# A change to a kernel

A Trainium2 kernel in raw Bass. Each change is traced through the code before it is run; then its result is given, and at the end why.

## The inputs

From the reference program:

~~~python
kernel_name = 'mk_seq_preln_d1_jaxref_r2_746ca2'
~~~

The reference program's inputs, by name, type and shape:

~~~text
L0_attn_x: float32 [8, 1024, 512]
L0_attn_w_qkv: float32 [512, 1536]
L0_attn_wo: float32 [512, 512]
L0_attn_lambda_q1: float32 [32]
L0_attn_lambda_q2: float32 [32]
L0_attn_lambda_k1: float32 [32]
L0_attn_lambda_k2: float32 [32]
L0_attn_norm_w: float32 [16, 32]
L0_ffn_fast_b: float32 [16, 16]
L0_ffn_w_fc: float32 [2048, 512]
L0_ffn_w_proj: float32 [512, 2048]
L0_ffn_u: float32 [2048, 16]
L0_ffn_v: float32 [16, 512]
L0_ffn_gate: float32 []
~~~

## The kernel

This version passes the check below. Parts that the changes do not touch are left out, as marked.

~~~python
import numpy as np
import concourse.bass as bass
from concourse import mybir
from contextlib import ExitStack
F32 = mybir.dt.float32
FR = mybir.dt.float32r
BF16 = mybir.dt.bfloat16
I32 = mybir.dt.int32
ALU = mybir.AluOpType
ACT = mybir.ActivationFunctionType
AX = mybir.AxisListType
B, S, E, H, HD = 8, 1024, 512, 16, 32
HID, RANK = 2048, 16
NP = H // 2
# ... lines 15 to 18 left out
RING, NPB = 2, 4
NPAIR = B * NP
NSLOT = 16 * NPAIR
NC = 2 * B
NB2 = B * S // 512
TILES = (0, 4, 1, 5, 2, 6, 3, 7)
PIECES = {0: (0, 0, 6), 1: (0, 6, 12), 2: (1, 0, 8), 3: (1, 8, 12), 4: (2, 0, 6), 5: (2, 6, 12)}
STG = 8
# ... lines 27 to 29 left out
def n_add(P, j, t):
    return (2 * P + j) * 7 + max(t, 1)
# ... lines 32 to 44 left out
def build(nc, x, wqkv, wo, lq1, lq2, lk1, lk2, norm_w, fast_b, w_fc, w_proj, u, v, gate, out):
    x2d = nc.dram_tensor("x2_scratch", [B * S, E], F32, kind="Internal").ap()
    qsc = nc.dram_tensor("q_scratch", [2, 4, 8, 3, 16, S], F32, kind="Internal").ap()
    ksc = nc.dram_tensor("k_scratch", [2, 4, 8, 3, 16, S], F32, kind="Internal").ap()
    vsc = nc.dram_tensor("v_scratch", [2, NP, 128, 8, 64], F32, kind="Internal").ap()
    out_rows = out.rearrange("b s e -> (b s) e")
    with ExitStack() as top:
        ps = top.enter_context(nc.psum_tensor("ps", [128, 8, 512], F32))
        def sem(name):
            return top.enter_context(nc.semaphore(name))
        def sbuf(ctx, name, shape, dt=F32):
            return ctx.enter_context(nc.sbuf_tensor(name, shape, dt))
        ident = sbuf(top, "ident", [128, 128])
        small = sbuf(top, "small", [128, 64])
# ... lines 59 to 83 stand in the diff
        on = sbuf(g1, "on", [128, E])
        oth = sbuf(g1, "oth", [128, 4, 128], FR)
        otl = sbuf(g1, "otl", [128, 4, 128], FR)
# ... lines 87 to 94 left out
        rs = sbuf(g1, "rs", [128, 16])
        ln_t = sbuf(g1, "ln_t", [128, 24])
        nmx = sbuf(g1, "nmx", [128, 28])
# ... lines 98 to 147 stand in the diff
        s_stg = [sem(f"s_stg{k}") for k in range(2)]
        s_vsg = [sem(f"s_vsg{k}") for k in range(2)]
        s_ring = [sem(f"s_ring{k}") for k in range(RING)]
# ... lines 151 to 157 stand in the diff
        s_pool, s_cst, s_wh, s_wl, s_woh, s_wol, s_lame, s_lamv = (
            sem(n) for n in ("s_pool", "s_cst", "s_wh", "s_wl", "s_woh", "s_wol", "s_lame", "s_lamv"))
        s_lnv, s_lna = sem("s_lnv"), sem("s_lna")
        s_xt, s_xth, s_xtl, s_tile, s_qh, s_ql, s_qx, s_v, s_flv, s_flp = (
            sem(n) for n in ("s_xt", "s_xth", "s_xtl", "s_tile", "s_qh", "s_ql", "s_qx", "s_v", "s_flv", "s_flp"))
        s_sc, s_exp, s_add, s_pv, s_gpe, s_gdve = (
            sem(n) for n in ("s_sc", "s_exp", "s_add", "s_pv", "s_gpe", "s_gdve"))
# ... lines 165 to 170 stand in the diff
            sem(n) for n in ("s_yt", "s_yh", "s_yl", "s_zp", "s_za", "s_zv", "s_up", "s_rb", "s_sb", "s_hh", "s_hl",
                             "s_dn", "s_dfin", "s_fo", "s_res"))
        def stage(Q):
            return stp[:, Q % STG] if Q < 16 else stg[:, Q % 2]
        def stored(e, Q):
            if Q < 16:
                e.wait_ge(s_stp[Q % STG], 48 * (Q // STG + 1))
            else:
                e.wait_ge(s_stg[Q % 2], 48 * (Q // 2 - 7))
        wqk = wqkv.rearrange("(k p) n -> p k n", p=128)
        nwr = norm_w.rearrange("(p h) d -> h d p", h=2)
        wsrc = [w_fc[i * 512:(i + 1) * 512, :].rearrange("(t p) e -> p t e", p=128) for i in range(4)] + \
               [w_proj[i * 128:(i + 1) * 128, :] for i in range(4)]
# ... lines 184 to 195 stand in the diff
            e.memset(eps5, 1e-5).then_inc(s_pool, 1)
            e.memset(eps6, 1e-6).then_inc(s_pool, 1)
            e.wait_ge(s_pool, 4)
            e.affine_select(out=ident[:], in_=ident[:], compare_op=ALU.not_equal, fill=1.0, base=0,
                            pattern=[[-1, 128]], channel_multiplier=1).then_inc(s_pool, 1)
            e.affine_select(out=ind[:], in_=ind[:], compare_op=ALU.is_ge, fill=0.0, base=0, pattern=[[-16, 8]],
                            channel_multiplier=1).then_inc(s_pool, 1)
# ... lines 203 to 214 stand in the diff
                e.wait_ge(s_xt, 4 * C)
            e.dma_start(xin[:], x_chunk(C)).then_inc(s_x, 16)
        def sync_store_qk(e, b, c, i):
            m, Q = TILES[i], (2 * b + c) * 8 + i
            sc = (qsc if m < 4 else ksc)[b % 2, m % 4]
            e.wait_ge(s_qh, Q + 1)
            e.wait_ge(s_ql, Q + 1)
            if c == 0 and b >= 2:
                last = (b - 2) * NP + 2 * (m % 4)
# ... lines 224 to 228 left out
        def sync_store_v(e, b, c, st):
            t, V = 4 * c + st, (2 * b + c) * 4 + st
            e.wait_ge(s_v, V + 1)
            if b >= 2 and t in (0, 4):
                last = (b - 1) * NP - 1
# ... lines 234 to 268 left out
        def sync_shift(e, P):
# ... lines 270 to 274 left out
            for hh in range(2):
                for c in range(2):
                    row = 64 * hh + 48 + c
# ... lines 278 to 287 stand in the diff
            b, p = divmod(X, NP)
            if d == 13:
                if X:
                    e.wait_ge(s_x2, 16 * X)
                e.dma_start(xr[:], x[b].rearrange("(d g) e -> g d e", g=32)[4 * p:4 * p + 4]).then_inc(s_xr, 16)
            if d == 16:
                e.wait_ge(s_x2v, X + 1)
                rows = x2d[b * S:(b + 1) * S, :].rearrange("(d g) e -> g d e", g=32)[4 * p:4 * p + 4]
                e.dma_start(rows, xr[:]).then_inc(s_x2, 16)
        def sync_posts(e, P, d):
# ... lines 298 to 305 stand in the diff
            e.wait_ge(s_res, 4 * n + rt + 1)
            rows = n * 512 + rt * 128
            e.dma_start(out_rows[rows:rows + 128, :], fo[:, rt, :]).then_inc(s_out[rt], 16)
        def sync_program(e):
# ... lines 310 to 329 left out
            for P in range(NPAIR):
                w, more = P // 4, 3 * P + 24 < 24 * B
                for d in range(8):
# ... lines 333 to 338 left out
                    if d in (2, 7) and P + 1 < NPAIR:
                        sync_load_v(e, P + 1, d // 7)
# ... lines 341 to 366 stand in the diff
                        sync_out(e, n - 1, rt)
                    if n + 1 < NB2:
# ... lines 369 to 378 left out
        def tile_read(e, T):
            C, i = divmod(T, 12)
            if i < 8:
                e.wait_ge(s_ql, 8 * C + i + 1)
            else:
                e.wait_ge(s_v, 4 * C + i - 7)
# ... lines 385 to 439 left out
        def pe_score(e, P, k, c):
# ... lines 441 to 449 left out
            for hh in range(2):
                rows = slice(64 * hh, 64 * hh + ROWS)
                ins = e.matmul(ps[:, 2 * c + hh, :], kst[rows, r, j, t * 128:(t + 1) * 128],
                               qst[rows, r, j, c * 512:(c + 1) * 512], start=True, stop=True)
            ins.then_inc(s_sc, 1)
        def pe_pv(e, gg):
            P, k = divmod(gg, 16)
            j, t, r, sl = k // 8, k % 8, P % RING, gg % NPB
            e.wait_ge(s_exp, n_half(gg, 1))
            if k == 0:
                e.wait_ge(s_va[r], 16 * (P // RING + 1))
            if k == 4:
                e.wait_ge(s_vb[r], 16 * (P // RING + 1))
            if t == 0:
                if P:
                    e.wait_ge(s_pt, 2 * (P - 1) + j + 1)
                else:
                    e.wait_ge(s_xtl, 12)
                if j == 0:
                    e.wait_ge(s_xtl, turned(P))
                    if P >= 2:
                        e.wait_ge(s_otl, P - 1)
                elif P:
                    e.wait_ge(s_rmln, P)
            for hh in range(2):
                for c in range(2):
                    c4 = 2 * hh + c
                    ins = e.matmul(ps[32 * c4:32 * c4 + 32, 4 + j, :], vst[:, r, t, 32 * hh:32 * hh + 32],
                                   pr[:, sl, c, hh, :], start=(t == 0), stop=(t == 7), skip_group_check=True)
            ins.then_inc(s_pv, 1)
        def pe_sum(e, X, j):
            e.wait_ge(s_add, n_add(X, j, 7))
            if j == 0:
                e.wait_ge(s_rln, 2 * X)
                e.wait_ge(s_flv, 6 * min((X + 1) // NP + 1, B) - 1)
            else:
                e.wait_ge(s_rln, 2 * X + 1)
                if X >= 2:
                    e.wait_ge(s_x2v, X - 1)
            for hh in range(2):
                for c in range(2):
                    c4 = 2 * hh + c
                    t = e.matmul(ps[32 * c4:32 * c4 + 32, 7, :], ones[:], acc[:, j, (2 * c + hh) * 512:(2 * c + hh + 1) * 512],
                                 start=True, stop=True, skip_group_check=True)
            t.then_inc(s_sum, 1)
        def pe_post(e, X, d):
# ... lines 496 to 505 left out
            if d == 7:
# ... lines 507 to 511 left out
                for kk in range(4):
                    t = e.transpose(ps[:, 4, kk * 128:(kk + 1) * 128], on[:, kk * 128:(kk + 1) * 128], ident[:])
                t.then_inc(s_tr, 1)
# ... lines 515 to 522 stand in the diff
                    for i, (o_, w_) in enumerate(((oth, woh), (oth, wol), (otl, woh))):
                        t = e.matmul(ps[:, 7, :], o_[:, kk, :], w_[:, kk, :], start=(kk == 0 and i == 0),
# ... lines 525 to 527 left out
        def pe_posts(e, P, d):
            for a in range(3, 0, -1):
                pe_post(e, P - a, 8 * (a - 1) + d)
        def pe_up(e, n, i):
            bf, uu = n % 2, n * 16 + i
# ... lines 533 to 538 stand in the diff
            for k in range(4):
                for y_ in (yh, yl):
                    e.matmul(ps[:, bk, :], tT[:, k, i * 128:(i + 1) * 128], y_[:, bf, k, :], start=(m == 0), stop=False)
# ... lines 542 to 545 left out
            e.matmul(ps[:, bk, :], w2s[:, i * 128:(i + 1) * 128], zt[:, bf, :], start=False, stop=True) \
                .then_inc(s_up, 1)
# ... lines 548 to 553 stand in the diff
                for part, h_ in enumerate((hh_, hl_)):
                    t = e.matmul(ps[:, rt, :], h_[:, uu % 3, rt * 128:(rt + 1) * 128], tP[:, i, :],
# ... lines 556 to 560 left out
        def pe_turn_rows(e, n, k):
            bk = 6 + k % 2
            e.wait_ge(s_lnv, 16 * (2 * B + n + 1))
            if k >= 2:
                e.wait_ge(s_yl, 4 * n + k - 1)
            elif n:
# ... lines 567 to 617 stand in the diff
                pe_turn(e, 0, k, k)
            for T in range(24):
# ... lines 620 to 635 left out
            for P in range(NPAIR):
                q = P % NP
                for d in range(8):
# ... lines 639 to 645 left out
                    last = 3 * P + 24 >= 24 * B
# ... lines 647 to 652 left out
                    if d in PIECES and 3 * P + 24 < 24 * B:
                        a, n0, n1 = PIECES[d]
                        T = 24 + 3 * P + a
# ... lines 656 to 661 left out
                    if q == NP - 1 and P + 1 < NPAIR:
                        if d in (2, 3):
                            pe_flag(e, P // NP + 1, d - 2)
                        if d == 4:
                            flag = load_flag(e, P // NP + 1)
                    if turn_at(P, d):
# ... lines 668 to 701 stand in the diff
                    pe_up(e, n, i)
                    if i:
# ... lines 704 to 709 stand in the diff
                        if i == 14:
# ... lines 711 to 722 left out
        def act_tile(e, T, bk):
            C, i = divmod(T, 12)
            e.wait_ge(s_tile, T + 1)
            if i < 8:
                Q = C * 8 + i
# ... lines 728 to 764 left out
        def act_post(e, X, d, half):
            if not 0 <= X < NPAIR:
                return
            if d == 1 and half == 0:
                act_sum_ln(e, X, 1)
                act_sum_exp(e, X, 1)
            if d == 2 and half == 0:
                e.wait_ge(s_ot, X + 1)
                if X:
                    e.wait_ge(s_on, X)
                e.activation(sq[:], ot[:], ACT.Square).then_inc(s_osq, 1)
            if d == 4 and half == 0:
                e.wait_ge(s_rms, X + 1)
                e.activation(sq[:], ps[:, 5, :], ACT.Ln, bias=eps6, scale=1.0 / HD).then_inc(s_rmln, 1)
            if d == 4 and half == 1:
                e.wait_ge(s_rmln, X + 1)
                e.activation(sq[:], sq[:], ACT.Exp, scale=-0.5).then_inc(s_rmex, 1)
            if d == 7 and half == 1:
                e.wait_ge(s_tr, X + 1)
                if X:
                    e.wait_ge(s_owo, X)
                e.activation(oth[:], ps[:, 4, :].rearrange("p (k n) -> p k n", k=4), ACT.Copy).then_inc(s_oth, 1)
# ... lines 787 to 805 stand in the diff
                e.wait_ge(s_up, 16 * (n - 1))
            e.activation(yh[:, n % 2, k, :], ps[:, 6 + k % 2, :], ACT.Copy).then_inc(s_yh, 1)
# ... lines 808 to 815 left out
        def scalar_program(e):
# ... lines 817 to 826 left out
            for T in range(24):
# ... lines 828 to 833 left out
                if T == 20:
                    e.wait_ge(s_wo, 16)
# ... lines 836 to 844 stand in the diff
                    if P % 4 == 0 and d == 6 and w + 3 < NC:
# ... lines 846 to 849 left out
                    if d in (1, 3, 5) and more:
# ... lines 851 to 886 stand in the diff
                    uu = n * 16 + i
                    e.wait_ge(s_up, uu + 1)
# ... lines 889 to 930 left out
        def dve_ln_step(e, C, n):
            att = C < 2 * B
            xi, xo = (xin, xin) if att else (x2[:, C % 2], xn)
            st_, mv_, ln_, rs_ = (st6, mv, ln_t, rs) if att else (st62, mv2, ln2, rs2)
            if n == 0:
                if att:
                    e.wait_ge(s_x, 16 * (C + 1))
                else:
                    f = C - 2 * B
                    e.wait_ge(s_x2l[f % 2], 16 * (f // 2 + 1))
            if n < 4:
                dve_stats(e, C, n, xi, st_)
            elif n == 4:
                dve_gather(e, C, st_, mv_)
            elif n == 6:
                dve_newton(e, C, mv_, ln_, rs_)
            elif n > 6:
                if n == 7 and C > 2 * B:
                    e.wait_ge(s_yt, 4 * (C - 2 * B))
                dve_apply(e, C, n - 7, xi, xo, mv_, rs_)
# ... lines 951 to 953 left out
        def dve_low(e, T, bk):
            C, i = divmod(T, 12)
            if i < 8:
                Q = C * 8 + i
                e.wait_ge(s_qh, Q + 1)
                e.tensor_tensor(stage(Q)[:, 1, :], ps[:, bk, :], stage(Q)[:, 0, :], ALU.subtract).then_inc(s_ql, 1)
        def dve_bound(e, T):
            C, i = divmod(T, 12)
            if i < 8:
                Q, col = C * 8 + i, (C % 2) * 8 + TILES[i]
# ... lines 964 to 1021 left out
        def dve_post(e, X, d, half):
# ... lines 1023 to 1051 left out
        def dve_posts(e, P, d, half):
            for a in range(3, 0, -1):
                dve_post(e, P - a, 8 * (a - 1) + d, half)
        def dve_sum(e, X):
# ... lines 1056 to 1088 stand in the diff
            for hh in range(2):
                e.memset(kst[64 * hh + 32:64 * hh + 64, :, :, :].bitcast(F32), 1.0).then_inc(s_cst, 1)
# ... lines 1091 to 1097 stand in the diff
            for i in range(2):
                e.tensor_tensor(lam[:, 2 * i, :], lam[:, 2 * i, :], lam[:, 2 * i + 1, :], ALU.mult).then_inc(s_lamv, 1)
# ... lines 1100 to 1136 left out
            for P in range(NPAIR):
                w, q, more = P // 4, P % NP, 3 * P + 24 < 24 * B
                for d in range(8):
                    for half in range(2):
# ... lines 1141 to 1149 left out
                        if P % 4 < 2 and w + 3 < NC:
                            for n in (rest if P % 4 else steps).get((d, half), ()):
# ... lines 1152 to 1212 stand in the diff
                    uu = n * 16 + i
                    e.wait_ge(s_rb, uu + 1)
                    if uu >= 2:
                        e.wait_ge(s_hh, uu - 1)
                    e.tensor_tensor(sb2[:, uu % 2, :], rb[:, uu % 2, :], rb[:, uu % 2, :], ALU.mult).then_inc(s_sb, 1)
# ... lines 1218 to 1223 stand in the diff
                    if i in (1, 2) and n:
                        for rt in (2 * i - 2, 2 * i - 1):
# ... lines 1226 to 1241 left out
        def dve_low_rank(e, n):
            e.wait_ge(s_za, 2 * (n + 1))
            e.tensor_tensor(zt[64:96, n % 2, :], ps[64:96, 6, :], zq[64:96, :], ALU.subtract).then_inc(s_zv, 1)
            e.tensor_copy(zt[96:128, n % 2, :], ps[96:128, 6, :]).then_inc(s_zv, 1)
        def dve_finish(e, n, rt):
# ... lines 1247 to 1252 stand in the diff
            e.tensor_tensor(fo[:, rt, :], fo[:, rt, :], x2[:, n % 2, rt, :], ALU.add).then_inc(s_res, 1)
        with nc.Block() as block:
# ... lines 1255 to 1281 left out
~~~

## The check

Each version is built for the chip and then run in the instruction-level simulator with its race detector on. The run must end, and the outputs must be finite and agree with the reference within bounds. A version can fail by a data race, a semaphore race, a deadlock, NaN or inf, wrong values, a read of memory that it has not written, or a refusal by the build. The simulator fills memory that was never written with NaN and refuses most reads of bytes that still belong to an earlier tile.

## Change 1, to the kernel above

~~~diff
--- before.py
+++ after.py
@@ -59,25 +59,64 @@
         ind = sbuf(top, "ind", [128, 8])
         scf = sbuf(top, "scf", [128, 4, 16])
         scp = sbuf(top, "scp", [128, 4, 4])
+        scq = sbuf(top, "scq", [128, 4, 4])
         eps5, eps6, neglam, gatec = small[:, 0:1], small[:, 1:2], small[:, 2:3], small[:, 3:4]
         dt_ = small[:, 8:16]
         g1 = top.enter_context(ExitStack())
         with ExitStack() as al:
-            wf = sbuf(al, "wf", [128, 3, HID])
-            ta = sbuf(al, "ta", [128, 2, HID])
+            wf = sbuf(al, "wf", [128, 2, HID])
+            ta = sbuf(al, "ta", [128, HID])
+            tt = sbuf(al, "tt", [128, HID])
+            tT = sbuf(al, "tT", [128, 4, HID], FR)
+            tP = sbuf(al, "tP", [128, 16, E], FR)
+            us = sbuf(al, "us", [128, 16, RANK])
+            fba = sbuf(al, "fba", [128, 128])
+            vrep = sbuf(al, "vrep", [128, E])
+            mv2 = sbuf(al, "mv2", [128, 4, 2])
+            st62 = sbuf(al, "st62", [128, 4, 6])
+            rs2 = sbuf(al, "rs2", [128, 16])
+            ln2 = sbuf(al, "ln2", [128, 24])
+        with ExitStack() as al:
+            w2s = sbuf(al, "w2s", [128, HID], FR)
+            zt = sbuf(al, "zt", [128, 2, 512], FR)
+            zq = sbuf(al, "zq", [128, 512], FR)
+            prow = sbuf(al, "prow", [128, E])
+            hh_ = sbuf(al, "hh_", [128, 3, 512], FR)
+            vth = sbuf(al, "vth", [128, 4, 128], FR)
+            hl_ = sbuf(al, "hl_", [128, 3, 512], FR)
+            vtl = sbuf(al, "vtl", [128, 4, 128], FR)
         wqh = sbuf(g1, "wqh", [128, 4, 3 * E], FR)
         wql = sbuf(g1, "wql", [128, 4, 3 * E], FR)
-        woh = sbuf(g1, "woh", [128, 4, E], FR)
-        wol = sbuf(g1, "wol", [128, 4, E], FR)
+        xth = sbuf(g1, "xth", [128, 2, 4, 512], FR)
+        xtl = sbuf(g1, "xtl", [128, 2, 4, 512], FR)
+        xin = sbuf(g1, "xin", [128, 4, E])
+        stg = sbuf(g1, "stg", [128, 2, 2, 512], FR)
+        vsg = sbuf(g1, "vsg", [128, 2, E])
+        with ExitStack() as al:
+            x2 = sbuf(al, "x2", [128, 2, 4, E])
+            xn = sbuf(al, "xn", [128, 4, E])
+            rb = sbuf(al, "rb", [128, 2, 512])
+            ut = sbuf(al, "ut", [128, 2, 128])
+            dg = sbuf(al, "dg", [128, 4, 128])
+            on1 = sbuf(al, "on1", [128, 128])
+            sbuf(al, "gap", [128, 128])
+            yh = sbuf(al, "yh", [128, 2, 4, 512], FR)
+            yl = sbuf(al, "yl", [128, 2, 4, 512], FR)
+            with ExitStack() as al2:
+                fbm = sbuf(al2, "fbm", [128, 8, 128])
+            sb2 = sbuf(al, "sb2", [128, 2, 512])
+            fo = sbuf(al, "fo", [128, 4, E])
+        with ExitStack() as al:
+            wst = sbuf(al, "wst", [128, 4, 3 * E])
+        with ExitStack() as al:
+            stp = sbuf(al, "stp", [128, STG, 2, 512], FR)
+        pr = sbuf(g1, "pr", [128, NPB, 2, 2, 512])
+        acc = sbuf(g1, "acc", [128, 2, 2 * S])
         qst = sbuf(g1, "qst", [128, RING, 2, S], FR)
         kst = sbuf(g1, "kst", [128, RING, 2, S], FR)
         vst = sbuf(g1, "vst", [128, RING, 8, 64])
-        acc = sbuf(g1, "acc", [128, 2, 2 * S])
-        xin = sbuf(g1, "xin", [128, 4, E])
-        xth = sbuf(g1, "xth", [128, 2, 4, 512], FR)
-        xtl = sbuf(g1, "xtl", [128, 2, 4, 512], FR)
-        stg = sbuf(g1, "stg", [128, 2, 2, 512], FR)
-        vsg = sbuf(g1, "vsg", [128, 2, E])
+        woh = sbuf(g1, "woh", [128, 4, E], FR)
+        wol = sbuf(g1, "wol", [128, 4, E], FR)
         rl = sbuf(g1, "rl", [128, 2, E])
         ot = sbuf(g1, "ot", [128, E])
         sq = sbuf(g1, "sq", [128, E])
@@ -98,50 +137,7 @@
         nfl = sbuf(g1, "nfl", [8, 8])
         fl = sbuf(g1, "fl", [1, 1], I32)
         lam = on[:, 0:4 * HD].rearrange("p (a d) -> p a d", a=4)
-        with ExitStack() as al:
-            pr = sbuf(al, "pr", [128, NPB, 2, 2, 512])
-        with ExitStack() as al:
-            wst = sbuf(al, "wst", [128, 4, 3 * E])
-        with ExitStack() as al:
-            stp = sbuf(al, "stp", [128, STG, 2, 512], FR)
         wos = acc[:, 0, :].rearrange("p (k n) -> p k n", k=4)
-        g1.close()
-        g2 = top.enter_context(ExitStack())
-        with ExitStack() as al:
-            zt = sbuf(al, "zt", [128, 2, 512], FR)
-            zq = sbuf(al, "zq", [128, 512], FR)
-            rb = sbuf(al, "rb", [128, 2, 512])
-            sb2 = sbuf(al, "sb2", [128, 2, 512])
-            hh_ = sbuf(al, "hh_", [128, 3, 512], FR)
-            hl_ = sbuf(al, "hl_", [128, 3, 512], FR)
-            fo = sbuf(al, "fo", [128, 4, E])
-        sbuf(g2, "wf_place", [128, 3, HID])
-        sbuf(g2, "ta_place", [128, 2, HID])
-        tT = sbuf(g2, "tT", [128, 4, HID], FR)
-        tP = sbuf(g2, "tP", [128, 16, E], FR)
-        w2s = sbuf(g2, "w2s", [128, HID], FR)
-        vth = sbuf(g2, "vth", [128, 4, 128], FR)
-        vtl = sbuf(g2, "vtl", [128, 4, 128], FR)
-        prow = sbuf(g2, "prow", [128, E])
-        x2 = sbuf(g2, "x2", [128, 2, 4, E])
-        xn = sbuf(g2, "xn", [128, 4, E])
-        mv2 = sbuf(g2, "mv2", [128, 4, 2])
-        st62 = sbuf(g2, "st62", [128, 4, 6])
-        rs2 = sbuf(g2, "rs2", [128, 16])
-        ln2 = sbuf(g2, "ln2", [128, 24])
-        with ExitStack() as al:
-            tt = sbuf(al, "tt", [128, 2, HID])
-            us = sbuf(al, "us", [128, 16, RANK])
-            ut = sbuf(al, "ut", [128, 2, 128])
-            fba = sbuf(al, "fba", [128, 128])
-            fbm = sbuf(al, "fbm", [128, 8, 128])
-            vrep = sbuf(al, "vrep", [128, E])
-            w2t = sbuf(al, "w2t", [128, 512], FR)
-            dg = sbuf(al, "dg", [128, 4, 128])
-            on1 = sbuf(al, "on1", [128, 128])
-        with ExitStack() as al:
-            yh = sbuf(al, "yh", [128, 2, 4, 512], FR)
-            yl = sbuf(al, "yl", [128, 2, 4, 512], FR)
         s_small, s_x, s_wo, s_xr, s_x2 = (sem(n) for n in ("s_small", "s_x", "s_wo", "s_xr", "s_x2"))
         s_w = [sem(f"s_w{k}") for k in range(4)]
         s_stp = [sem(f"s_stp{k}") for k in range(STG)]
@@ -151,7 +147,7 @@
         s_shift = [sem(f"s_shift{k}") for k in range(RING)]
         s_va = [sem(f"s_va{k}") for k in range(RING)]
         s_vb = [sem(f"s_vb{k}") for k in range(RING)]
-        s_wf = [sem(f"s_wf{k}") for k in range(3)]
+        s_wf = [sem(f"s_wf{k}") for k in range(2)]
         s_u, s_fb = sem("s_u"), sem("s_fb")
         s_x2l = [sem(f"s_x2l{k}") for k in range(2)]
         s_out = [sem(f"s_out{k}") for k in range(4)]
@@ -165,6 +161,7 @@
         s_sum, s_rln, s_rex, s_pt, s_ot, s_osq, s_rms, s_rmln, s_rmex, s_on, s_tr, s_oth, s_otl, s_owo, s_x2v = (
             sem(n) for n in ("s_sum", "s_rln", "s_rex", "s_pt", "s_ot", "s_osq", "s_rms", "s_rmln", "s_rmex", "s_on",
                              "s_tr", "s_oth", "s_otl", "s_owo", "s_x2v"))
+        s_scl, s_lru = sem("s_scl"), sem("s_lru")
         s_abs, s_tern, s_ttr, s_tt, s_w2p, s_w2a, s_w2v, s_vta, s_vtv, s_prow = (
             sem(n) for n in ("s_abs", "s_tern", "s_ttr", "s_tt", "s_w2p", "s_w2a", "s_w2v", "s_vta", "s_vtv", "s_prow"))
         s_yt, s_yh, s_yl, s_zp, s_za, s_zv, s_up, s_rb, s_sb, s_hh, s_hl, s_dn, s_dfin, s_fo, s_res = (
@@ -184,12 +181,9 @@
         fb4 = fast_b.unsqueeze(1).broadcast_to([RANK, 4, RANK])
         def x_chunk(C):
             return x[C // 2, (C % 2) * 512:(C % 2) * 512 + 512, :].rearrange("(t p) e -> p t e", p=128)
-        def wf_parts(i):
-            if i < 4:
-                return [(scf, 4 * i + t, slice(t * 512, t * 512 + 512)) for t in range(4)]
-            return [(scp, i - 4, slice(0, 2048))]
-        def n_abs(i):
-            return 4 * (i + 1) if i < 4 else 16 + i - 3
+        def wf_part(i, a):
+            sc, col = (scf, 4 * i + a) if i < 4 else (scp, i - 4)
+            return sc, col, slice(a * 512, a * 512 + 512)
         def gpsimd_program(e):
             e.memset(ident[:], 0.0).then_inc(s_pool, 1)
             e.memset(ind[:], 1.0).then_inc(s_pool, 1)
@@ -203,12 +197,11 @@
             e.wait_ge(s_pool, 6)
             e.affine_select(out=ind[:], in_=ind[:], compare_op=ALU.is_ge, fill=0.0, base=15, pattern=[[16, 8]],
                             channel_multiplier=-1).then_inc(s_pool, 1)
-            e.wait_ge(s_owo, NPAIR)
-            e.wait_ge(s_x2v, NPAIR)
-            e.wait_ge(s_otl, NPAIR)
-            e.wait_ge(s_x2, 16 * NPAIR)
+            for r in range(2):
+                e.wait_ge(s_vsg[r], 16 * 2 * NC)
             e.memset(fba[:], 0.0).then_inc(s_pool, 1)
             e.memset(vrep[:], 0.0).then_inc(s_pool, 1)
+            e.wait_ge(s_sum, 2 * NPAIR)
             e.memset(on1[:], 1.0).then_inc(s_pool, 1)
         def sync_x(e, C):
             if C:
@@ -278,10 +271,22 @@
                     e.dma_start(qst[row:row + 1, r, :, :].bitcast(F32).rearrange("o j (st i) -> o (j st) i", i=128),
                                 mh[16 * hh:16 * hh + 16, c, :].bitcast(F32)).then_inc(s_shift[r], 16)
         def sync_weights(e, i):
-            if i >= 3:
-                e.wait_ge(s_tern, i - 2)
-            dst = wf[:, i % 3, :].rearrange("p (t e) -> p t e", t=4) if i < 4 else wf[:, i % 3, :]
-            e.dma_start(dst, wsrc[i]).then_inc(s_wf[i % 3], 16)
+            if i >= 2:
+                e.wait_ge(s_tern, 4 * (i - 1))
+            else:
+                e.wait_ge(s_tile, 24 * B)
+            dst = wf[:, i % 2, :].rearrange("p (t e) -> p t e", t=4) if i < 4 else wf[:, i % 2, :]
+            e.dma_start(dst, wsrc[i]).then_inc(s_wf[i % 2], 16)
+        def sync_low_rank(e):
+            for r in range(2):
+                e.wait_ge(s_vsg[r], 16 * 2 * NC)
+            e.dma_start(us[:], u.rearrange("(t p) r -> p t r", p=128)).then_inc(s_u, 16)
+            e.wait_ge(s_pool, 9)
+            for t8 in range(8):
+                e.dma_start(fba[16 * t8:16 * t8 + 16, :].rearrange("p (q c) -> p q c", q=4)[:, :, 0:16], fb4) \
+                    .then_inc(s_fb, 16)
+            for q4 in range(4):
+                e.dma_start(vrep[32 * q4:32 * q4 + 16, :], v).then_inc(s_fb, 16)
         def sync_post(e, X, d):
             if not 0 <= X < NPAIR:
                 return
@@ -298,8 +303,12 @@
             for a in range(3, 0, -1):
                 sync_post(e, P - a, 8 * (a - 1) + d)
         def sync_rows(e, n):
+            e.wait_ge(s_x2, 16 * NP * (n // 2 + 1))
             if n >= 2:
                 e.wait_ge(s_res, 4 * (n - 1))
+            else:
+                e.wait_ge(s_pv, NSLOT)
+                e.wait_ge(s_add, n_add(NPAIR - 1, 1, 7))
             e.dma_start(x2[:, n % 2, :, :], x2d[n * 512:(n + 1) * 512, :].rearrange("(t p) e -> p t e", p=128)) \
                 .then_inc(s_x2l[n % 2], 16)
         def sync_out(e, n, rt):
@@ -341,26 +350,20 @@
                     if d == 7 and P % 4 == 3 and w + 4 < NC:
                         sync_x(e, w + 4)
                     if d == 7 and P == NPAIR - NP - 1:
-                        e.wait_ge(s_tile, 24 * B)
-                        for i in range(3):
-                            sync_weights(e, i)
+                        sync_weights(e, 0)
+                        sync_weights(e, 1)
+                    if d == 1 and P == NPAIR - NP:
+                        sync_low_rank(e)
+                    if d == 7 and NPAIR - NP <= P < NPAIR - 2:
+                        sync_weights(e, P - (NPAIR - NP) + 2)
                     sync_posts(e, P, d)
-            for d in range(24):
-                sync_posts(e, NPAIR + d // 8, d % 8)
-            e.wait_ge(s_x2, 16 * NPAIR)
-            e.wait_ge(s_otl, NPAIR)
-            e.wait_ge(s_owo, NPAIR)
-            e.dma_start(us[:], u.rearrange("(t p) r -> p t r", p=128)).then_inc(s_u, 16)
+            sync_post(e, NPAIR - 3, 16)
+            sync_post(e, NPAIR - 2, 13)
             sync_rows(e, 0)
             sync_rows(e, 1)
-            e.wait_ge(s_pool, 10)
-            for t8 in range(8):
-                e.dma_start(fba[16 * t8:16 * t8 + 16, :].rearrange("p (q c) -> p q c", q=4)[:, :, 0:16], fb4) \
-                    .then_inc(s_fb, 16)
-            for q4 in range(4):
-                e.dma_start(vrep[32 * q4:32 * q4 + 16, :], v).then_inc(s_fb, 16)
-            for i in range(3, 8):
-                sync_weights(e, i)
+            sync_post(e, NPAIR - 2, 16)
+            sync_post(e, NPAIR - 1, 13)
+            sync_post(e, NPAIR - 1, 16)
             for n in range(NB2):
                 if n:
                     for rt in range(4):
@@ -515,8 +518,10 @@
             if d in (14, 15):
                 if d == 14:
                     e.wait_ge(s_otl, X + 1)
-                    e.wait_ge(s_rln, min(2 * X + 5, 2 * NPAIR))
+                    e.wait_ge(s_rln, 2 * X + 5 if X < NPAIR - 2 else 2 * NPAIR - (X == NPAIR - 2))
                     e.wait_ge(s_wol, 1)
+                    if X == NPAIR - 1:
+                        e.wait_ge(s_yl, 4)
                     if X:
                         e.wait_ge(s_x2v, X)
                 for kk in range(2 * d - 28, 2 * d - 26):
@@ -533,6 +538,11 @@
             bk = 4 + uu % 2
             if uu >= 2:
                 e.wait_ge(s_rb, uu - 1)
+            elif uu == 0:
+                e.wait_ge(s_otl, NPAIR)
+                e.wait_ge(s_w2v, 6)
+            else:
+                e.wait_ge(s_rmln, NPAIR)
             if i == 0:
                 e.wait_ge(s_yl, 4 * (n + 1))
             m = 0
@@ -548,6 +558,11 @@
         def pe_down(e, n, i):
             uu = n * 16 + i
             e.wait_ge(s_hl, uu + 1)
+            if uu == 0:
+                e.wait_ge(s_w2v, 6)
+                e.wait_ge(s_vtv, 2)
+                e.wait_ge(s_prow, 2)
+                e.wait_ge(s_tt, 32)
             for rt in range(4):
                 if i == 0 and n:
                     e.wait_ge(s_fo, 4 * (n - 1) + rt + 1)
@@ -567,51 +582,57 @@
                 e.wait_ge(s_zv, 2 * n)
                 e.wait_ge(s_za, 2 * n)
                 e.wait_ge(s_yl, 4 * n)
+            else:
+                e.wait_ge(s_tt, 32)
+                e.wait_ge(s_rln, 2 * NPAIR)
             for st in range(4):
                 t = e.transpose(ps[:, bk, st * 128:(st + 1) * 128], xn[:, st, k * 128:(k + 1) * 128], ident[:])
             t.then_inc(s_yt, 1)
         def pe_low_rank(e, n):
             e.wait_ge(s_yl, 4 * (n + 1))
+            if n == 0:
+                e.wait_ge(s_vtv, 2)
             i = 0
             for k in range(4):
                 for y_ in (yh, yl):
                     t = e.matmul(ps[:, 6, :], vth[:, k, :], y_[:, n % 2, k, :], start=(i == 0), stop=(i == 7))
                     i += 1
             t.then_inc(s_zp, 1)
-        def pe_ternary(e, i):
-            e.wait_ge(s_tern, i + 1)
-            for m in range(4):
-                u4 = 4 * i + m
-                bk = u4 % 8
-                if u4 >= 8:
-                    e.wait_ge(s_tt, u4 - 7)
-                if i == 5 and m == 0:
-                    e.wait_ge(s_vtv, 2)
-                for k in range(4):
-                    t = e.transpose(ps[:, bk, k * 128:(k + 1) * 128],
-                                    tt[:, i % 2, (4 * m + k) * 128:(4 * m + k + 1) * 128], ident[:])
-                t.then_inc(s_ttr, 1)
-        def pe_low_rank_weights(e):
-            e.wait_ge(s_tt, 20)
+        def pe_ternary(e, i, m):
+            u4 = 4 * i + m
+            e.wait_ge(s_tern, u4 + 1)
+            if u4:
+                e.wait_ge(s_tt, u4)
+            else:
+                tile_read(e, 24 * B - 1)
+            for k in range(4):
+                t = e.transpose(ps[:, 6, k * 128:(k + 1) * 128], tt[:, (4 * m + k) * 128:(4 * m + k + 1) * 128], ident[:])
+            t.then_inc(s_ttr, 1)
+        def pe_low_rank_factors(e):
+            e.wait_ge(s_exp, 2 * NSLOT)
             e.wait_ge(s_w2v, 1)
             for g in range(2):
                 t = e.transpose(ps[:, 1, g * 128:(g + 1) * 128], us[:, 8 * g:8 * g + 8, :].rearrange("p t r -> p (t r)"),
                                 ident[:])
             t.then_inc(s_w2p, 1)
-            e.wait_ge(s_w2v, 2)
-            for n in range(4):
-                bk = 2 + n % 2
-                if n >= 2:
-                    e.wait_ge(s_w2v, 3 + n - 2)
-                for t4 in range(4):
-                    i = 4 * n + t4
-                    t = e.matmul(ps[:, bk, t4 * 128:(t4 + 1) * 128], fbm[:, i % 8, :], ut[:, i // 8, :], start=True,
-                                 stop=True)
-                t.then_inc(s_w2p, 1)
             e.wait_ge(s_fb, 16 * 12)
             for k in range(4):
-                t = e.transpose(ps[:, 4, k * 128:(k + 1) * 128], vrep[:, k * 128:(k + 1) * 128], ident[:])
+                t = e.transpose(ps[:, 0, k * 128:(k + 1) * 128], vrep[:, k * 128:(k + 1) * 128], ident[:])
             t.then_inc(s_w2p, 1)
+        def pe_low_rank_weights(e, n):
+            bk = 2 + n % 2
+            e.wait_ge(s_w2v, 2 if n < 2 else n + 1)
+            for t4 in range(4):
+                i = 4 * n + t4
+                t = e.matmul(ps[:, bk, t4 * 128:(t4 + 1) * 128], fbm[:, i % 8, :], ut[:, i // 8, :], start=True,
+                             stop=True)
+            t.then_inc(s_w2p, 1)
+        def pe_row_scales(e):
+            e.wait_ge(s_pool, 10)
+            e.wait_ge(s_prow, 1)
+            e.wait_ge(s_w2v, 2)
+            e.matmul(ps[:, 1, :], on1[:], dg[:].rearrange("p a n -> p (a n)"), start=True, stop=True) \
+                .then_inc(s_w2p, 1)
         def tensor_program(e):
             e.wait_ge(s_pool, 7)
             for k in range(4):
@@ -668,34 +689,34 @@
                         e.wait_ge(s_pt, 2 * P + (1 if d == 6 else 0))
                         pe_turn(e, *turn_at(P, d))
                     pe_posts(e, P, d)
+                    if last and d >= 6:
+                        pe_ternary(e, P - (NPAIR - NP), d - 6)
+                    if last and d < 2 and P > NPAIR - NP:
+                        pe_ternary(e, P - (NPAIR - NP) - 1, d + 2)
                     if d == 5 and P + 1 < NPAIR:
                         pe_shift(e, flag, P + 1)
                     pe_score(e, P, k + 1, 1)
                     if gg + 2 < NSLOT:
                         pe_score(e, (gg + 2) // 16, (gg + 2) % 16, 0)
-            for d in range(24):
-                if d == 0:
-                    pe_pv(e, NSLOT - 3)
-                    pe_pv(e, NSLOT - 2)
-                if d == 1:
-                    pe_pv(e, NSLOT - 1)
-                    pe_sum(e, NPAIR - 1, 1)
-                pe_posts(e, NPAIR + d // 8, d % 8)
-            e.wait_ge(s_x2v, NPAIR)
-            e.wait_ge(s_rmln, NPAIR)
-            e.wait_ge(s_pt, 2 * NPAIR)
-            for i in range(5):
-                pe_ternary(e, i)
-            pe_low_rank_weights(e)
-            for i in range(5, 8):
-                pe_ternary(e, i)
-            e.wait_ge(s_tt, 32)
-            e.wait_ge(s_prow, 1)
-            e.matmul(ps[:, 0, :], on1[:], dg[:].rearrange("p a n -> p (a n)"), start=True, stop=True) \
-                .then_inc(s_w2p, 1)
-            e.wait_ge(s_prow, 2)
+            pe_pv(e, NSLOT - 3)
+            pe_pv(e, NSLOT - 2)
+            pe_ternary(e, 7, 2)
+            pe_pv(e, NSLOT - 1)
+            pe_ternary(e, 7, 3)
+            pe_post(e, NPAIR - 2, 14)
+            pe_post(e, NPAIR - 2, 15)
+            pe_low_rank_factors(e)
+            e.wait_ge(s_x2v, NPAIR - 1)
+            pe_sum(e, NPAIR - 1, 1)
+            pe_low_rank_weights(e, 0)
+            pe_low_rank_weights(e, 1)
+            pe_row_scales(e)
+            pe_post(e, NPAIR - 1, 3)
+            pe_low_rank_weights(e, 2)
+            pe_low_rank_weights(e, 3)
             for k in range(4):
                 pe_turn_rows(e, 0, k)
+            pe_post(e, NPAIR - 1, 7)
             pe_low_rank(e, 0)
             for n in range(NB2):
                 for i in range(16):
@@ -704,6 +725,9 @@
                         pe_down(e, n, i - 1)
                     elif n:
                         pe_down(e, n - 1, 15)
+                    if n == 0 and i == 1:
+                        pe_post(e, NPAIR - 1, 14)
+                        pe_post(e, NPAIR - 1, 15)
                     if n + 1 < NB2:
                         if 10 <= i < 14:
                             pe_turn_rows(e, n + 1, i - 10)
@@ -787,19 +811,23 @@
         def act_posts(e, P, d, half):
             for a in range(3, 0, -1):
                 act_post(e, P - a, 8 * (a - 1) + d, half)
-        def act_magnitudes(e, i):
-            e.wait_ge(s_wf[i % 3], 16 * (i // 3 + 1))
-            if i >= 2:
-                e.wait_ge(s_tern, i - 1)
-            for sc, col, cs in wf_parts(i):
-                e.activation(ta[:, i % 2, cs], wf[:, i % 3, cs], ACT.Abs, accum_out=sc[:, 3, col:col + 1]) \
-                    .then_inc(s_abs, 1)
-        def act_ternary(e, i):
-            for m in range(4):
-                u4 = 4 * i + m
-                e.wait_ge(s_ttr, u4 + 1)
-                dst = tT[:, :, u4 * 128:(u4 + 1) * 128] if i < 4 else tP[:, 4 * m:4 * m + 4, (i - 4) * 128:(i - 3) * 128]
-                e.activation(dst, ps[:, u4 % 8, :].rearrange("p (k n) -> p k n", k=4), ACT.Copy).then_inc(s_tt, 1)
+        def act_magnitudes(e, i, a):
+            e.wait_ge(s_wf[i % 2], 16 * (i // 2 + 1))
+            if i:
+                e.wait_ge(s_tern, 4 * i)
+            cs = wf_part(i, a)[2]
+            total = scf[:, 3, 4 * i + a:4 * i + a + 1] if i < 4 else scq[:, i - 4, a:a + 1]
+            e.activation(ta[:, cs], wf[:, i % 2, cs], ACT.Abs, accum_out=total).then_inc(s_abs, 1)
+        def act_ternary(e, i, m):
+            u4 = 4 * i + m
+            e.wait_ge(s_ttr, u4 + 1)
+            if u4 == 0:
+                e.wait_ge(s_xtl, 4 * NC)
+            if u4 == 16:
+                stored(e, 8 * NC - 1)
+                stored(e, 8 * NC - 2)
+            dst = tT[:, :, u4 * 128:(u4 + 1) * 128] if i < 4 else tP[:, 4 * m:4 * m + 4, (i - 4) * 128:(i - 3) * 128]
+            e.activation(dst, ps[:, 6, :].rearrange("p (k n) -> p k n", k=4), ACT.Copy).then_inc(s_tt, 1)
         def act_turn_rows(e, n, k):
             e.wait_ge(s_yt, 4 * n + k + 1)
             if n >= 2 and k == 0:
@@ -836,9 +864,12 @@
                     e.activation(woh[:], wos, ACT.Copy).then_inc(s_woh, 1)
             for P in range(NPAIR):
                 w, more = P // 4, 3 * P + 24 < 24 * B
+                tile = P - (NPAIR - NP)
                 for d in range(8):
                     k = 2 * d
                     act_exp(e, P, k, 0)
+                    if d in (0, 3) and tile >= 0:
+                        act_magnitudes(e, tile, 2 if d else 0)
                     if d == 5:
                         act_sum_ln(e, P, 0)
                         act_sum_exp(e, P, 0)
@@ -851,36 +882,34 @@
                         act_tile(e, 24 + 3 * P + d // 2, 6)
                     if turn_at(P, d):
                         act_turn(e, *turn_at(P, d))
+                    if d in (2, 3) and tile >= 0:
+                        act_magnitudes(e, tile, 2 * d - 3)
                     act_posts(e, P, d, 1)
+                    if d >= 6 and tile >= 0:
+                        act_ternary(e, tile, d - 6)
+                    if d < 2 and tile >= 1:
+                        act_ternary(e, tile - 1, d + 2)
                     act_exp(e, P, k + 1, 1)
-            e.wait_ge(s_tile, 24 * B)
-            for i in range(2):
-                act_magnitudes(e, i)
-            for d in range(24):
-                for half in range(2):
-                    act_posts(e, NPAIR + d // 8, d % 8, half)
-            e.wait_ge(s_x2, 16 * NPAIR)
-            for i in range(5):
-                if i + 2 < 8:
-                    act_magnitudes(e, i + 2)
-                act_ternary(e, i)
-            for n in range(4):
-                e.wait_ge(s_w2p, n + 2)
-                if n:
-                    e.wait_ge(s_w2v, 2 + n)
-                e.activation(w2t[:], ps[:, 2 + n % 2, :], ACT.Copy).then_inc(s_w2a, 1)
-            e.wait_ge(s_w2p, 6)
-            vps = ps[:, 4, :].rearrange("p (k n) -> p k n", k=4)
+            act_ternary(e, 7, 2)
+            act_ternary(e, 7, 3)
+            act_post(e, NPAIR - 1, 1, 0)
+            e.wait_ge(s_w2p, 2)
+            e.wait_ge(s_tern, 32)
+            e.wait_ge(s_ttr, 32)
+            vps = ps[:, 0, :].rearrange("p (k n) -> p k n", k=4)
             e.activation(vth[:, :, 0:96], vps[:, :, 0:96], ACT.Copy)
             e.activation(vtl[:, :, 96:128], vps[:, :, 96:128], ACT.Copy).then_inc(s_vta, 1)
-            for i in range(5, 8):
-                if i + 2 < 8:
-                    act_magnitudes(e, i + 2)
-                act_ternary(e, i)
+            for n in range(4):
+                e.wait_ge(s_w2p, (3, 4, 6, 7)[n])
+                e.activation(w2s[:, n * 512:(n + 1) * 512], ps[:, 2 + n % 2, :], ACT.Copy).then_inc(s_w2a, 1)
+                if n == 1:
+                    act_post(e, NPAIR - 1, 2, 0)
+            act_post(e, NPAIR - 1, 4, 0)
+            act_post(e, NPAIR - 1, 4, 1)
             act_ln(e, 2 * B, mv2, ln2, rs2)
-            e.wait_ge(s_prow, 2)
             for k in range(4):
                 act_turn_rows(e, 0, k)
+            act_post(e, NPAIR - 1, 7, 1)
             act_low_rank(e, 0)
             for n in range(NB2):
                 for i in range(16):
@@ -1056,33 +1085,49 @@
             e.wait_ge(s_rex, 2 * X + 1)
             e.wait_ge(s_pv, 16 * X + 8)
             e.tensor_tensor(rl[:, 0, :], ps[:, 4, :], rl[:, 0, :], ALU.mult).then_inc(s_pt, 1)
-        def dve_ternary(e, i):
-            fc, bf = i < 4, i % 2
+        def n_scale(i):
+            return 7 * i + max(i - 4, 0)
+        def dve_ternary_scale(e, i):
+            fc, c = i < 4, n_scale(i)
             sc, c0, n = (scf, 4 * i, 4) if fc else (scp, i - 4, 1)
             cols = slice(c0, c0 + n)
-            e.wait_ge(s_abs, n_abs(i))
-            c = dve_count[0]
+            e.wait_ge(s_abs, 4 * i + 4)
+            if not fc:
+                e.tensor_reduce(scp[:, 3, cols], scq[:, i - 4, :], AX.X, ALU.add).then_inc(s_scl, 1)
+                c += 1
+                e.wait_ge(s_scl, c)
             e.tensor_scalar(sc[:, 0, cols], sc[:, 3, cols], 1.0 / (512 if fc else 2048), 1e-5, ALU.mult, ALU.max) \
-                .then_inc(s_cst, 1)
-            e.wait_ge(s_cst, c + 1)
-            e.tensor_scalar(sc[:, 1, cols], sc[:, 0, cols], 0.5, None, ALU.mult).then_inc(s_cst, 1)
-            e.tensor_scalar(sc[:, 2, cols], sc[:, 0, cols], -0.5, None, ALU.mult).then_inc(s_cst, 1)
-            e.wait_ge(s_cst, c + 3)
-            parts = wf_parts(i)
-            for _, col, cs in parts:
-                e.tensor_scalar(ta[:, bf, cs], wf[:, i % 3, cs], sc[:, 2, col:col + 1], None, ALU.is_lt) \
-                    .then_inc(s_cst, 1)
-            if i >= 2:
-                e.wait_ge(s_ttr, 4 * (i - 1))
-            for a, (_, col, cs) in enumerate(parts):
-                e.wait_ge(s_cst, c + 4 + a)
-                ins = e.scalar_tensor_tensor(out=tt[:, bf, cs], in0=wf[:, i % 3, cs], scalar=sc[:, 1, col:col + 1],
-                                             in1=ta[:, bf, cs], op0=ALU.is_gt, op1=ALU.subtract)
-            ins.then_inc(s_tern, 1)
-            dve_count[0] += 3 + len(parts)
-        dve_count = [0]
+                .then_inc(s_scl, 1)
+            e.wait_ge(s_scl, c + 1)
+            e.tensor_scalar(sc[:, 1, cols], sc[:, 0, cols], 0.5, None, ALU.mult).then_inc(s_scl, 1)
+            e.tensor_scalar(sc[:, 2, cols], sc[:, 0, cols], -0.5, None, ALU.mult).then_inc(s_scl, 1)
+            e.wait_ge(s_scl, c + 3)
+            for a in range(4):
+                _, col, cs = wf_part(i, a)
+                e.tensor_scalar(ta[:, cs], wf[:, i % 2, cs], sc[:, 2, col:col + 1], None, ALU.is_lt).then_inc(s_scl, 1)
+        def dve_ternary(e, i, a):
+            sc, col, cs = wf_part(i, a)
+            if i:
+                e.wait_ge(s_ttr, 4 * i)
+            e.wait_ge(s_scl, n_scale(i + 1) - 3 + a)
+            e.scalar_tensor_tensor(out=tt[:, cs], in0=wf[:, i % 2, cs], scalar=sc[:, 1, col:col + 1], in1=ta[:, cs],
+                                   op0=ALU.is_gt, op1=ALU.subtract).then_inc(s_tern, 1)
+        def dve_low_rank_u(e):
+            e.wait_ge(s_scl, n_scale(4))
+            e.reciprocal(scf[:, 1, :], scf[:, 0, :]).then_inc(s_lru, 1)
+            e.wait_ge(s_lru, 1)
+            e.wait_ge(s_small, 16 * 9)
+            e.tensor_scalar(scf[:, 2, :], scf[:, 1, :], gatec, None, ALU.mult).then_inc(s_lru, 1)
+            e.wait_ge(s_lru, 2)
+            e.wait_ge(s_u, 16)
+            for t in range(16):
+                ins = e.tensor_scalar(us[:, t, :], us[:, t, :], scf[:, 2, t:t + 1], None, ALU.mult)
+            ins.then_inc(s_w2v, 1)
+        def dve_low_rank_weights(e, n):
+            e.wait_ge(s_w2a, n + 1)
+            rw, cols = slice(32, 64), slice(n * 512, (n + 1) * 512)
+            e.tensor_tensor(w2s[rw, cols], ps[rw, 2 + n % 2, :], w2s[rw, cols], ALU.subtract).then_inc(s_w2v, 1)
         def vector_program(e):
-            dve_count[0] = 0
             e.memset(blk[:], 0.0).then_inc(s_cst, 1)
             e.memset(ones[:], 1.0).then_inc(s_cst, 1)
             e.memset(mx[:], 0.0).then_inc(s_cst, 1)
@@ -1091,7 +1136,6 @@
             e.wait_ge(s_cst, 1)
             for i in range(4):
                 e.memset(blk[32 * i:32 * i + 32, 32 * i:32 * i + 32], 1.0).then_inc(s_cst, 1)
-            dve_count[0] = 9
             for n in range(5):
                 dve_ln_step(e, 0, n)
             e.wait_ge(s_small, 16 * 9)
@@ -1152,61 +1196,49 @@
                                 dve_ln_step(e, w + 3, n)
                         if q == NP - 1 and P + 1 < NPAIR and (d, half) in ((1, 1), (2, 1), (3, 1)):
                             dve_flag(e, P // NP + 1, d - 1)
+                        tile = P - (NPAIR - NP)
+                        if tile >= 0 and (d, half) == (4, 0):
+                            dve_ternary_scale(e, tile)
+                        if tile >= 0 and (d, half) in ((5, 1), (6, 0)):
+                            for a in range(2):
+                                dve_ternary(e, tile, 2 * (d - 5) + a)
+                        if tile == 6 and (d, half) == (0, 0):
+                            dve_low_rank_u(e)
                         dve_add(e, P, 2 * d + half)
                         if q == NP - 1 and P + 1 < NPAIR and (d, half) == (4, 0):
                             flag = load_flag(e, P // NP + 1)
                         if P + 1 < NPAIR and (d, half) == (5, 0):
                             dve_shift(e, flag, P + 1)
-            for d in range(24):
-                for half in range(2):
-                    dve_posts(e, NPAIR + d // 8, d % 8, half)
-            e.wait_ge(s_x2, 16 * NPAIR)
-            for i in range(5):
-                dve_ternary(e, i)
-            c = dve_count[0]
-            e.reciprocal(scf[:, 1, :], scf[:, 0, :]).then_inc(s_cst, 1)
-            e.wait_ge(s_cst, c + 1)
-            e.wait_ge(s_small, 16 * 9)
-            e.tensor_scalar(scf[:, 2, :], scf[:, 1, :], gatec, None, ALU.mult).then_inc(s_cst, 1)
-            e.wait_ge(s_cst, c + 2)
-            dve_count[0] += 2
-            e.wait_ge(s_u, 16)
-            for t in range(16):
-                ins = e.tensor_scalar(us[:, t, :], us[:, t, :], scf[:, 2, t:t + 1], None, ALU.mult)
-            ins.then_inc(s_w2v, 1)
+            dve_post(e, NPAIR - 2, 16, 0)
             e.wait_ge(s_fb, 16 * 12)
+            e.wait_ge(s_pv, NSLOT)
             for t8 in range(8):
                 e.tensor_scalar(fbm[:, t8, :], fba[:], ind[:, t8:t8 + 1], None, ALU.mult)
             e.wait_ge(s_w2p, 1)
+            e.wait_ge(s_sum, 2 * NPAIR)
             e.tensor_copy(ut[:].rearrange("p g n -> p (g n)"), ps[:, 1, 0:256]).then_inc(s_w2v, 1)
-            for n in range(4):
-                e.wait_ge(s_w2a, n + 1)
-                for q4 in range(4):
-                    rw = slice(32 * q4, 32 * q4 + 32)
-                    cols = slice(n * 512, (n + 1) * 512)
-                    if q4 == 1:
-                        ins = e.tensor_tensor(w2s[rw, cols], ps[rw, 2 + n % 2, :], w2t[rw, :], ALU.subtract)
-                    else:
-                        ins = e.tensor_copy(w2s[rw, cols], ps[rw, 2 + n % 2, :])
-                ins.then_inc(s_w2v, 1)
-            e.wait_ge(s_vta, 1)
-            low = slice(96, 128)
-            e.tensor_tensor(vth[:, :, low], ps[:, 4, :].rearrange("p (k n) -> p k n", k=4)[:, :, low], vtl[:, :, low],
-                            ALU.subtract).then_inc(s_vtv, 2)
-            for i in range(5, 8):
-                dve_ternary(e, i)
-            for n in range(5):
-                dve_ln_step(e, 2 * B, n)
             for n in range(4):
                 ins = e.tensor_scalar(dg[:, n, :], ident[:], scp[:, 0, n:n + 1], None, ALU.mult)
             ins.then_inc(s_prow, 1)
+            dve_post(e, NPAIR - 1, 1, 0)
+            e.wait_ge(s_vta, 1)
+            low = slice(96, 128)
+            e.tensor_tensor(vth[:, :, low], ps[:, 0, :].rearrange("p (k n) -> p k n", k=4)[:, :, low], vtl[:, :, low],
+                            ALU.subtract).then_inc(s_vtv, 2)
+            dve_low_rank_weights(e, 0)
+            dve_low_rank_weights(e, 1)
+            e.wait_ge(s_w2p, 5)
+            e.tensor_copy(prow[:], ps[:, 1, :]).then_inc(s_prow, 1)
+            for n in range(5):
+                dve_ln_step(e, 2 * B, n)
+            dve_low_rank_weights(e, 2)
+            dve_low_rank_weights(e, 3)
+            dve_post(e, NPAIR - 1, 4, 1)
             for n in range(6, 11):
                 dve_ln_step(e, 2 * B, n)
-            e.wait_ge(s_w2p, 7)
-            e.tensor_copy(prow[:], ps[:, 0, :]).then_inc(s_prow, 1)
-            e.wait_ge(s_prow, 2)
             for k in range(4):
                 dve_turn_rows(e, 0, k)
+            dve_post(e, NPAIR - 1, 7, 1)
             dve_low_rank(e, 0)
             for n in range(NB2):
                 for i in range(16):
@@ -1218,6 +1250,8 @@
                     e.wait_ge(s_hh, uu + 1)
                     e.tensor_tensor(hl_[:, uu % 3, :], sb2[:, uu % 2, :], hh_[:, uu % 3, :], ALU.subtract) \
                         .then_inc(s_hl, 1)
+                    if n == 0 and i == 2:
+                        dve_post(e, NPAIR - 1, 16, 0)
                     if i == 0 and n:
                         for rt in range(4):
                             dve_finish(e, n - 1, rt)
@@ -1247,6 +1281,8 @@
             e.wait_ge(s_dfin, 4 * n + rt + 1)
             if n:
                 e.wait_ge(s_out[rt], 16 * n)
+            else:
+                e.wait_ge(s_owo, NPAIR)
             e.tensor_tensor(fo[:, rt, :], ps[:, rt, :], prow[:], ALU.mult).then_inc(s_fo, 1)
         def dve_residual(e, n, rt):
             e.wait_ge(s_fo, 4 * n + rt + 1)
~~~

### Trace

**Step 1. Hunks in order.**
- Allocation: `scq` is added. `wf` goes to 2 slots, and `ta` and `tt` to one. Feed-forward buffers are overlaid on `wqh…vsg` and on `pr/acc/qst/kst`. `w2t` is gone.
- Semaphores: `s_wf` has 2 entries; `s_scl` and `s_lru` are new.
- `wf_part` replaces `wf_parts` and `n_abs`.
- GpSimd: waits on `s_vsg` and `s_sum` replace the end-of-attention waits.
- Sync: weights, `us`, `fba` and `vrep` load during pairs 55 to 61. The 24-step post tail becomes five `sync_post` calls.
- PE: `pe_post`, `pe_up`, `pe_down`, `pe_turn_rows` and `pe_low_rank` get waits. Ternary transposes use bank 6 inside the loop, factors use banks 0 to 3, and the tail is an explicit list.
- ACT: magnitudes and ternary copies move into the loop; the tail is an explicit list.
- DVE: scale and ternary move into the loop; the tail is an explicit list. `dve_finish` waits on `s_owo`.

**Step 2. Layout.** In bytes from the base of `g1`:
- `wqh` 0–24576, `wql` to 49152, `xth` to 65536, `xtl` to 81920, `xin` to 90112, `stg` to 98304, `vsg` to 102400.
- Over them: `wf` 0–16384, `ta` to 24576, `tt` to 32768, `tT` to 65536, `tP` to 98304, then `us`, `fba`, `vrep` and the statistics to 102176.

The third layer fits too: `w2s+zt+zq+prow` = 16384, which is `wf`; `hh_+vth` = 8192, which is `ta`; `hl_+vtl` = 8192, which is `tt`. The second set puts `x2…gap` over `pr` (32768), `yh` over `acc`, `yl` over `qst`, and `fbm/sb2` and `fo` over the first 12288 bytes of `kst`. Growth is 64 bytes for `scq`.

**Step 3. Does the `wf` DMA overwrite weights still being read?** For i < 2 it waits `s_tile, 24 * B` = 192, so all projection tiles are finished on PE. For i = 2, `s_tern >= 4` means tile 0 is done with slot 0; for i = 7, `s_tern >= 24` covers tiles 0 to 5. Closed by `e.wait_ge(s_tern, 4 * (i - 1))`.

**Step 4. Scale counts.** Tiles 0 to 3 make 1+2+4 = 7 increments of `s_scl`; tiles 4 to 7 make 8. `n_scale(4)` = 28 and `n_scale(5)` = 36. For tile 0, the first ternary waits 7-3 = 4, the first `is_lt`. For tile 4, it waits 33: reduce 29, scale 30, halves 32, first `is_lt` 33. The counts agree, and each same-engine read-after-write has a wait, which the Trainium skill says VectorE needs.

**Step 5. Can the in-loop ternary chain lock?** Tile 0, P = 56:
- ACT magnitudes run at d = 0, 2, 3, 3, giving `s_abs` 4.
- DVE scale at (4,0) waits 4; ternaries at (5,1) and (6,0) raise `s_tern` to 4.
- PE transposes at d = 6 and 7 wait `s_tern` 1 and 2; m = 2 and 3 follow at P = 57, d = 0 and 1.
- ACT copies sit in the same places.

Tile 1's ternary at P = 57 (5,1) waits `s_ttr` 4, reached at d = 1. Tile 7 leaves m = 2, 3 to the PE and ACT tails, and both list them. No cycle here.

**Step 6. Are the `tT` and `tP` overlays ordered?** At `u4 == 0` ACT waits `s_xtl, 4 * NC` = 64, and the PE transposes it reads follow the projection matmuls. At `u4 == 16`, `stored` for 127 and 126 waits 48*56 on both `stg` slots. `us`, `fba` and `vrep` wait `16 * 2 * NC` = 512 on each `s_vsg`: 64 stores over two semaphores give 32*16 = 512, provided each left-out store adds 16. Bank 6 is first taken after `tile_read(e, 24 * B - 1)`, which is `s_v >= 64`. The bank of `pe_shift` is left out.

**Step 7. Do the explicit tails cover every post the old ones ran?** The removed tails ran posts for `NPAIR + d // 8, d % 8`, d = 0 to 23. In the loop, `dve_post(e, P - a, 8 * (a - 1) + d, half)` at P = 63 reaches:
- a = 3: X = 60, d = 16 to 23;
- a = 2: X = 61, d = 8 to 15;
- a = 1: X = 62, d = 0 to 7.

So the tails still owe X = 61 from d = 16, X = 62 from d = 8, and all of X = 63.

PE: for the printed values 7, 14 and 15, X = 61 is done in the loop; the list has (62,14), (62,15), (63,3), (63,7), (63,14), (63,15). Complete as far as printed.
ACT: 1, 2, 4, 4, 7 for X = 63. Complete.
Sync: d = 13 and 16. X = 61 owes 16, X = 62 both, X = 63 both. All five are listed.
DVE: the list is (62,16,0), (63,1,0), (63,4,1), (63,7,1), (63,16,0). Nothing is listed for X = 61.

**Step 8. Does X = 61 owe DVE anything at d = 16?** The body of `dve_post` is left out, so the trigger has to come from printed lines. Sync's d = 16 post waits `s_x2v, X + 1`. The output projection for X is issued at d = 14 and 15, and its residual add must follow. `pe_sum(X, 1)` waits `s_x2v, X - 1`, meaning pair X-2 has finished, which fits d = 16 of that pair. The DVE tail also calls (62,16,0) and (63,16,0) and nothing else above 7.

Could the add run at d = 15 instead? Then X = 61 would be served in the loop, but X = 62 would not: the loop gives it 0 to 7 and the tail only 16. At d = 14 X = 62 misses likewise. An add at d <= 7 precedes its own projection. For any single trigger after the projection, either 61 or 62 is missed. The old tail started with X = 61, d = 16, so the earlier version served it.

**Step 9. Following the missing increment.** With d = 16, half 0, X = 60 is served at P = 63, d = 0, so `s_x2v` stands at 61. In the PE tail, `pe_post(e, NPAIR - 2, 14)` runs `if X: e.wait_ge(s_x2v, X)`, a wait for 62. DVE's next post is (62,16,0), which needs the projection of X = 62; PE has not issued it. PE waits for DVE, and DVE for PE. Sync stops as well: `sync_post(e, NPAIR - 3, 16)` waits `s_x2v >= 62`. ACT goes on to `act_post(e, NPAIR - 1, 1, 0)` and stops, because `pe_sum(e, NPAIR - 1, 1)` stands behind the blocked PE. Even if DVE's left-out wait let (62,16,0) through, `s_x2v` would total 63 at most, and gpsimd's removed `e.wait_ge(s_x2v, NPAIR)` is not the only need: Sync's last post waits 64.

**Step 10. Remaining places, briefly.** `on1` waits `s_sum` 128, after the last `pr` reads. `fbm` over `kst` waits `s_pv, NSLOT`, behind all scores on PE. `sync_rows` waits `s_pv` and the last add before writing over `pr`. All of these are reached only in the tail, at or after the block.

**Step 11. Weighing.** The layout, counts and loop chain hold as far as printed. The DVE tail drops the residual post of pair 61, while PE and Sync still wait for its increment. That is met on every schedule and before any feed-forward output. The one reservation is that the body of `dve_post` is not printed. The version should stop with engines waiting on `s_x2v`.

Verdict before the run: it deadlocks (chance of passing: 4 in 100).

### Result

The version deadlocked.

~~~text
DeadlockException: Deadlock detected!
simulate(): machine quiescent with 30 timeline(s) still parked — deadlock:
  core 0 I-24495: parked on SemWait { wait: SyncWait { sync_type: semaphore, id: 179, ant_name: Some("s_x2v"), wait_mode: sem_ge_imm, wait_value: Some(62), wait_reg: None }, receive_overhead_ns: 29 }
  core 0 I-38624: parked on SemWait { wait: SyncWait { sync_type: semaphore, id: 165, ant_name: Some("s_sum"), wait_mode: sem_ge_imm, wait_value: Some(128), wait_reg: None }, receive_overhead_ns: 4 }
  core 0 I-50619: parked on SemWait { wait: SyncWait { sync_type: semaphore, id: 178, ant_name: Some("s_owo"), wait_mode: sem_ge_imm, wait_value: Some(63), wait_reg: None }, receive_overhead_ns: 11 }
  core 0 I-52936: parked on SemWait { wait: SyncWait { sync_type: semaphore, id: 165, ant_name: Some("s_sum"), wait_mode: sem_ge_imm, wait_value: Some(128), wait_reg: None }, receive_overhead_ns: 35 }
  core 0 I-55742: parked on SemWait { wait: S
~~~

## Trying a fix

Steps 7 to 9 already found this fault. I-24495 is parked on `s_x2v` for 62, the increment of pair 61, which the DVE tail omits. The waits for `s_sum` 128 and `s_owo` 63 stand behind it; the message is cut after those. The repair is the missing post, before that of pair 62.

~~~diff
--- before.py
+++ after.py
@@ -1210,4 +1210,5 @@
                         if P + 1 < NPAIR and (d, half) == (5, 0):
                             dve_shift(e, flag, P + 1)
+            dve_post(e, NPAIR - 3, 16, 0)
             dve_post(e, NPAIR - 2, 16, 0)
             e.wait_ge(s_fb, 16 * 12)
~~~

The added post raises `s_x2v` to 62, so PE can issue the projection of pair 62 and Sync can store pair 61. The posts of pairs 62 and 63 then bring the count to 64. Its inputs are likely ready, since pair 61's projection and `xr` load are issued inside the loop at P = 63. The main risk is a race among the overlaid buffers or PSUM banks of the tail, which the deadlock kept from running; the printed waits appear to cover them. Chance of passing: 80 in 100.

The patched version passed the check.

The run confirms that the one added call ends the deadlock and that the overlays and explicit tails pass under the race detector; the patched version was not run on a chip. It cures the fault, restoring a residual add that pair 61 needs, and gives up no part of the change. No further place to mend shows in the printed lines. That pair 61's inputs are ready was a guess at left-out waits.

## Why change 1 failed

The rule that decides the case comes from the code: every awaited count needs an instruction that increments it. Before the change, the uniform 24-step DVE tail kept it, since its first step served pair 61 at d = 16.

A chip would be harmed too, since the Trainium skill's page on debugging hangs names unsatisfiable semaphore waits as a cause of hangs; not run there.

The trace in hindsight. The forecast was right. Steps 7 to 9 decided it, by enumerating (X, d) over the loop's end and each engine's tail.

Step 8 had to do without the left-out body of `dve_post`. Its argument that any single trigger after the projection misses pair 61 or 62 carried it, and the passing run bears out d = 16, half 0. The parked wait on `s_owo` likely settles step 9's doubt whether (62,16,0) could go through: it could not.

To carry over. When a uniform drain loop after a software-pipelined main loop is replaced by an explicit list of calls, list for each engine every (item, stage) pair that the main loop leaves undone, and match each awaited semaphore count to a remaining increment.
